# A change to a kernel

A Trainium2 kernel in raw Bass. Each change is traced through the code before it is run; then its result is given, and at the end why.

## The inputs

From the reference program:

~~~python
kernel_name = 'mk_seq_preln_d1_jaxref_r4_292138'
_drawn_inputs = setup_inputs
def setup_inputs(seed: int=0):
    np.random.seed(seed)
    _w = jnp.asarray
    def _L0_attn_setup():
        import jax, jax.numpy as jnp
        import numpy as np
        DIM = 256
        N_HEADS = 16
        HEAD_DIM = DIM // N_HEADS
        D_LATENT = 64
        B, T = (1, 1024)
        key = jax.random.key(seed)
        ks = jax.random.split(key, 6)
        s = 0.02
        return {'x': jax.random.normal(ks[0], (B, T, DIM), dtype=jnp.float32), 'W_DKV': jax.random.normal(ks[1], (DIM, D_LATENT), dtype=jnp.float32) * s, 'W_UK': jax.random.normal(ks[2], (D_LATENT, DIM), dtype=jnp.float32) * s, 'W_UV': jax.random.normal(ks[3], (D_LATENT, DIM), dtype=jnp.float32) * s, 'W_UQ': jax.random.normal(ks[4], (DIM, DIM), dtype=jnp.float32) * s, 'W_O': jax.random.normal(ks[5], (DIM, DIM), dtype=jnp.float32) * s}
    _L0_attn_in = _L0_attn_setup()
    def _L0_ffn_setup():
        import jax, jax.numpy as jnp
        import numpy as np
        D_MODEL = 256
        D_FF = 512
        NUM_EXPERTS = 8
        TOP_K = 2
        BATCH, SEQ = (2, 512)
        key = jax.random.key(seed)
        ks = jax.random.split(key, 5)
        s = 0.02
        x = jax.random.normal(ks[0], (BATCH, SEQ, D_MODEL), jnp.float32)
        Wr = jax.random.normal(ks[1], (D_MODEL, NUM_EXPERTS), jnp.float32) * s
        temp = jnp.ones((1,), jnp.float32)
        W1 = jax.random.normal(ks[2], (NUM_EXPERTS, D_MODEL, 2 * D_FF), jnp.float32) * s
        b1 = jnp.zeros((NUM_EXPERTS, 2 * D_FF), jnp.float32)
        W2 = jax.random.normal(ks[3], (NUM_EXPERTS, D_FF, D_MODEL), jnp.float32) * s
        b2 = jnp.zeros((NUM_EXPERTS, D_MODEL), jnp.float32)
        return {'x': x, 'Wr': Wr, 'temp': temp, 'W1': W1, 'b1': b1, 'W2': W2, 'b2': b2}
    _L0_ffn_in = _L0_ffn_setup()
    _d = {'L0_attn_x': _L0_attn_in['x'], 'L0_attn_W_DKV': _L0_attn_in['W_DKV'], 'L0_attn_W_UK': _L0_attn_in['W_UK'], 'L0_attn_W_UV': _L0_attn_in['W_UV'], 'L0_attn_W_UQ': _L0_attn_in['W_UQ'], 'L0_attn_W_O': _L0_attn_in['W_O'], 'L0_ffn_Wr': _L0_ffn_in['Wr'], 'L0_ffn_temp': _L0_ffn_in['temp'], 'L0_ffn_W1': _L0_ffn_in['W1'], 'L0_ffn_b1': _L0_ffn_in['b1'], 'L0_ffn_W2': _L0_ffn_in['W2'], 'L0_ffn_b2': _L0_ffn_in['b2']}
    _x0 = _d['L0_attn_x']
    _d['L0_attn_x'] = jax.random.normal(jax.random.fold_in(jax.random.key(seed), 1), (4, 1024, 256), dtype=_x0.dtype)
    del _x0
    return _d
def setup_inputs(seed=0):
    import zlib
    import numpy as np
    out = dict(_drawn_inputs(seed))
    spreads = {'L0_ffn_b1': (0.0, 0.8), 'L0_ffn_b2': (0.0, 0.8)}
    factors = {'L0_attn_W_DKV': 8.0,
     'L0_attn_W_UK': 8.0,
     'L0_attn_W_UV': 8.0,
     'L0_attn_W_UQ': 8.0,
     'L0_attn_W_O': 8.0,
     'L0_ffn_W1': 3.029,
     'L0_ffn_W2': 3.007}
    for name, (base, spread) in spreads.items():
        noise = np.random.default_rng([zlib.crc32(name.encode()), seed]).standard_normal(out[name].shape)
        drawn = base * np.exp(spread * noise) if base else spread * noise
        out[name] = jnp.asarray(drawn.astype(out[name].dtype))
    for name, factor in factors.items():
        out[name] = (out[name] * factor).astype(out[name].dtype)
    return out
~~~

## The kernel

This version passes the check below. Parts that the changes do not touch are left out, as marked.

~~~python
from contextlib import ExitStack
import concourse.bass as bass
from concourse import mybir
F32 = mybir.dt.float32
F32R = mybir.dt.float32r
BF16 = mybir.dt.bfloat16
I32 = mybir.dt.int32
ALU = mybir.AluOpType
ACT = mybir.ActivationFunctionType
AX = mybir.AxisListType
P = 128
BATCH, SEQ, D = 4, 1024, 256
NTOK = BATCH * SEQ
DC = D // P
LAT = 64
HEADS, HD = 16, 16
QUAD = 4
NQUAD = BATCH * HEADS // QUAD
CHUNK = 512
NCHUNK = NTOK // CHUNK
TPC = CHUNK // P
QT = SEQ // P
EPS = 1e-5
SCALE = HD ** -0.5
EXPERTS, TOP, FF = 8, 2, 512
FC = FF // P
PARTS = 2
ROW_TILE = 64
STACK = 3 * HD
# ... lines 30 to 33 left out
HALF = 512
PER_HALF = HALF // P
UNITS = QT + PER_HALF
PROB_BLOCKS = [(0, 0), (1, 0), (2, 0), (3, 0), (0, 1), (1, 1), (2, 1), (3, 1), (4, 1), (5, 1), (6, 1), (7, 1)]
MAX_BLOCKS = [(1, 0), (2, 0), (3, 0), (4, 0), (0, 0), (5, 0), (4, 1), (6, 0), (5, 1), (6, 1), (7, 0), (7, 1)]
# ... lines 39 to 41 left out
    j, half = PROB_BLOCKS[u]
    first = max(0, j * P - half * HALF)
    return j, half, first, HALF - first, j >= half * PER_HALF
def max_unit(u):
    i, half = MAX_BLOCKS[u]
# ... lines 47 to 59 left out
RING = 4
NM, NS = 3, 3
NP = 16
LEAD = UNITS + 4
LAG = 2
TURN = 2
TOTAL = NQUAD * UNITS
PER_QUAD = UNITS * QUAD
# ... lines 68 to 74 stand in the diff
GROUP_END = [max(k for k, group in enumerate(GROUP_OF) if group == n) for n in range(9)]
# ... lines 76 to 86 stand in the diff
def at_chunk(step, first, count):
# ... lines 88 to 100 stand in the diff
        if at_chunk(step, 0, CHUNK_STEPS):
# ... lines 102 to 104 left out
        if at_route(step, ADD_AT, 2 * PAIRS) and at_route(step, ADD_AT, 2 * PAIRS)[1] % 2 == 0:
            b, k = at_route(step, ADD_AT, 2 * PAIRS)
            groups.append((step, ("add", b, k // 2)))
        if at_route(step, NORMAL_AT, PAIRS):
# ... lines 109 to 116 stand in the diff
SLOT_TILES = (TOP * NTOK + EXPERTS * (P - 1)) // P
# ... lines 118 to 123 left out
OUT_ROWS = NTOK + P
def fused_phase(nc, dram, x, w_dkv, w_uk, w_uv, w_uq, w_o, w_r, temp, w1, w2, out, arena, tables_of):
    BIG = 3.0e38
# ... lines 127 to 129 left out
    for step in range(TOTAL + TURN + 1):
# ... lines 131 to 135 left out
    aux_at = {group: k for k, (_, group) in enumerate(aux_groups())}
    with ExitStack() as ctx:
        def sb(name, shape, dt=F32):
            return ctx.enter_context(nc.sbuf_tensor(name, shape, dt))
        def ps(name, shape, dt=F32):
            return ctx.enter_context(nc.psum_tensor(name, shape, dt))
        def sem(name):
            return ctx.enter_context(nc.semaphore(name))
        def several(make, n, name, *rest):
            return [make(f"{name}{p}", *rest) for p in range(n)]
        q_st = [stacks[:, w, :, :] for w in range(RING)]
# ... lines 147 to 150 left out
        ident = sb("b_ident", [P, P])
# ... lines 152 to 156 left out
        max_rows = several(sb, 2, "b_max_rows", [PARTS * HT, P])
        ctx_out = several(sb, 2, "b_ctx_out", [P, SEQ])
# ... lines 159 to 173 left out
        part = several(sb, 2, "a_part", [P, PARTS, CHUNK], F32R)
        v_out = several(sb, 2, "a_v", [P, 2, D])
        wo = sb("c_wo", [P, DC, D])
        wr = sb("c_wr", [P, DC, EXPERTS])
        temp_in = sb("c_temp", [P, 1])
        inv_temp = sb("c_inv_temp", [P, 1])
        den_in = sb("c_den_in", [P, P])
        inv_den = sb("c_inv_den", [P, P])
        spread = sb("c_spread", [P, DC, SEQ])
# ... lines 183 to 191 left out
        first_row = sb("c_first_row", [P, BT, ROW])
        second_row = sb("c_second_row", [P, BT, ROW])
# ... lines 194 to 197 left out
        order = sb("r_order", tokens)
        logits = sb("r_logits", tokens)
        rank = sb("r_rank", tokens)
        second = sb("r_second", tokens)
        one_hot = several(sb, 2, "r_one_hot", tokens)
        picked = sb("r_picked", tokens)
        top = several(sb, 2, "r_top", [P, BT])
        key = sb("r_key", [P, BT])
        gap = sb("r_gap", [P, BT])
        power = sb("r_power", [P, BT])
        total = sb("r_total", [P, BT])
        slot_f = sb("r_slot_f", [P, BT])
        slot = several(sb, 2, "r_slot", [P, TOP, BT], I32)
# ... lines 211 to 216 stand in the diff
        scan_ones = sb("r_scan_ones", [P, EXPERTS * BT])
        running = sb("r_running", [P, EXPERTS, BT])
        at_slot = sb("r_at_slot", [P, EXPERTS, BT])
        count = sb("r_count", [P, EXPERTS])
        start = sb("r_start", [P, EXPERTS])
        base = sb("r_base", [P, EXPERTS])
        region = sb("r_region", [P, EXPERTS])
# ... lines 224 to 234 left out
        max_ps = several(ps, NM, "b_max_ps", [P, HALF])
        prob_ps = several(ps, NS, "b_prob_ps", [P, HALF])
# ... lines 237 to 248 stand in the diff
        zeroed = sem("a_zeroed")
# ... lines 250 to 278 left out
        aux_ps_ok = sem("x_aux_ps_ok")
        aux_copied = sem("x_aux_copied")
# ... lines 281 to 291 left out
        rows_ok = sem("b_rows_ok")
        rows_in = several(sem, RING, "b_rows_in")
# ... lines 294 to 298 left out
        ctx_st = several(sem, 2, "b_ctx_st")
        small_in = sem("c_small_in")
# ... lines 301 to 303 left out
        inv_den_ok = sem("c_inv_den_ok")
        inv_st = sem("c_inv_st")
        spread_in = sem("c_spread_in")
# ... lines 307 to 313 left out
        xn2_ok = sem("c_xn2_ok")
        copy_ok = sem("c_copy_ok")
        gap_ok = sem("r_gap_ok")
        power_ok = sem("r_power_ok")
        chosen_ok = sem("r_chosen_ok")
        route_chain = sem("r_route_chain")
        slot_ok = sem("r_slot_ok")
# ... lines 321 to 326 stand in the diff
        late_stats_ok = sem("l_stats_ok")
# ... lines 328 to 339 left out
        def _(sp):
# ... lines 341 to 365 left out
            def load_stack(g):
                b, w = divmod(g, RING)
                if g >= RING:
                    sp.wait_ge(prob_sc_ok, PER_QUAD * (g - RING + 1))
                c, first = divmod(w * QUAD, P // HD)
                if b == 0:
                    sp.wait_ge(start_part_st[c], 16 * 4)
                elif w == 0:
                    for p in range(2):
                        sp.wait_ge(part_st[p], 16 * 2 * DC * b)
                for stack, parts, runs in ((q_st[w], dram["q_parts"], Q_RUNS), (k_st[w], dram["k_parts"], K_RUNS)):
                    rows = parts[c].rearrange("g (r j s) n -> s (g r) j n", r=HD, s=2)
                    for s in range(2):
                        for to, start, n in runs:
                            to += s * ROW_TILE
                            sp.dma_start(stack[to:to + n * HD, :, :].bitcast(F32),
                                         rows[s][start:start + n * HD, first // 2:first // 2 + QUAD // 2,
                                                 b * SEQ:(b + 1) * SEQ]).then_inc(stack_ok[w], 16)
            def load_v(g):
# ... lines 385 to 390 left out
                if g:
# ... lines 392 to 418 stand in the diff
            def spread_den(b):
                sp.wait_ge(inv_den_ok, b + 1)
                if b:
                    sp.wait_ge(heads_ok, 2 * DC * b)
                sp.dma_start(dram["inv"][b * HEADS:(b + 1) * HEADS, :].rearrange("h (t n) -> (h t) n", n=P),
                             inv_den[:]).then_inc(inv_st, 16)
                sp.wait_ge(inv_st, 16 * (b + 1))
                for c in range(DC):
                    first = b * HEADS + c * (P // HD)
                    sp.dma_start(spread[:, c, :], dram["inv"][first:first + P // HD, :].unsqueeze(1).to_broadcast(
                        [P // HD, HD, SEQ])).then_inc(spread_in, 16)
            def load_x2(b):
                if b:
                    sp.wait_ge(xn2_ok, BT * b)
                    sp.wait_ge(x2_st, 16 * b)
                sp.dma_start(x2[:], x[b * SEQ:(b + 1) * SEQ, :].rearrange("(t p) d -> p t d", p=P)).then_inc(
                    x2_in, 16)
# ... lines 436 to 459 left out
            for n in range(4):
# ... lines 461 to 469 stand in the diff
                for j in range(2 * DC):
# ... lines 471 to 474 left out
                if s == UNITS:
                    sp.wait_ge(pad_row_ok, 1)
                    sp.dma_start(out[NTOK:OUT_ROWS, :], pad_row[:, 0:D]).then_inc(spare_st, 16)
# ... lines 478 to 488 stand in the diff
                g, u = divmod(s - LEAD - LAG - UNITS - 1, UNITS)
                if u == 0 and 0 <= g < NQUAD:
                    store_ctx(g)
# ... lines 492 to 507 stand in the diff
                sp.dma_start(w2_sb[:, e, :, :], w2[e].rearrange("(f p) n -> p f n", p=P)).then_inc(w_in[e], 16)
            sp.wait_ge(late_x2_ok, PAIRS)
            sp.dma_start(out[LATE * SEQ:BATCH * SEQ, :].rearrange("(t p) d -> p t d", p=P), x2[:]).then_inc(x2_st, 16)
# ... lines 511 to 517 left out
        def _(pool):
# ... lines 519 to 589 left out
            def second_weights(b):
                pool.wait_ge(slot_ok, TOP * b + 1)
                if b:
                    pool.wait_ge(second_in_slot, 16 * BT * b)
                nc.gpsimd.tensor_copy(second_row[:, :, ROW_W], second_weight[b % 2][:]).then_inc(second_ok, 1)
                nc.gpsimd.tensor_copy(second_row[:, :, ROW_ID].bitcast(I32), token_id[b % 2][:]).then_inc(second_ok, 1)
            def scatter(b, n):
                k, t = divmod(n, BT)
                row, done = (first_row, first_in_slot) if k == 0 else (second_row, second_in_slot)
                if n == 0:
                    pool.wait_ge(xn2_ok, BT * (b + 1))
# ... lines 601 to 615 stand in the diff
                    nc.gpsimd.tensor_copy(
                        wuq_rh[:, d, m * P:(m + 1) * P].rearrange("p (r h) -> p r h", r=HD),
                        wuq[:, d, m * P:(m + 1) * P].rearrange("p (h r) -> p r h", r=HD)).then_inc(w_order_ok, 1)
# ... lines 619 to 622 left out
            for c in range(2):
                tiles_of = slice(c * TPC, (c + 1) * TPC)
# ... lines 625 to 631 stand in the diff
                    pool.wait_ge(var_ok, chunk - 1)
# ... lines 633 to 638 left out
                for t in range(PAIRS):
                    if at_route(s, ADD_AT + 2 * t + 2):
                        residual(at_route(s, ADD_AT + 2 * t + 2)[0], t)
                if at_route(s, NORMAL_AT - 2):
# ... lines 643 to 652 stand in the diff
                unit = s - LEAD
# ... lines 654 to 663 left out
        def _(dve):
            done = {norm_chain: 0, norm2_chain: 0, route_chain: 0}
            def then(ins, on):
                done[on] += 1
                ins.then_inc(on, 1)
                dve.wait_ge(on, done[on])
            def wide(ap, n=EXPERTS):
                return ap.unsqueeze(2).to_broadcast([P, ap.shape[1], n])
# ... lines 672 to 712 left out
            def invert(b):
                dve.wait_ge(den_in_ok, 16 * (b + 1))
                if b:
                    dve.wait_ge(inv_st, 16 * b)
                nc.vector.reciprocal(inv_den[:], den_in[:]).then_inc(inv_den_ok, 1)
# ... lines 718 to 749 left out
            def start_rest(n):
                dve.wait_ge(start_hi_ok, n + 1)
                nc.vector.tensor_tensor(start_part[n][:, 1, :].bitcast(F32R), start_ps[(6 + n) % 8][:],
                                        start_part[n][:, 0, :], ALU.subtract).then_inc(start_lo_ok, 1)
            def late_heads(k):
# ... lines 755 to 764 stand in the diff
                dve.wait_ge(late_proj_ok, t + 1)
# ... lines 766 to 783 left out
            def batch_norm(b):
# ... lines 785 to 832 stand in the diff
                    nc.vector.tensor_copy(slot[b % 2][:, k, :], slot_f[:]).then_inc(slot_ok, 1)
# ... lines 834 to 868 left out
            nc.vector.tensor_copy(start_ckvT[:, CHUNK:2 * CHUNK], start_ps[5][0:LAT, :]).then_inc(start_ckvT_ok[1], 1)
# ... lines 870 to 878 stand in the diff
                    combine(NQUAD - 1, s - TOTAL)
                if at_chunk(s, -7, 1):
                    chunk_norm(at_chunk(s, -7, 1)[0])
                if at_chunk(s, -3, 2):
# ... lines 883 to 890 stand in the diff
                if at_route(s, NORMAL_AT - 3):
                    batch_norm(at_route(s, NORMAL_AT - 3)[0])
                if at_route(s, NORMAL_AT - 1, 2):
# ... lines 894 to 906 stand in the diff
            for t in range(PAIRS):
# ... lines 908 to 910 left out
            for t in range(BT):
# ... lines 912 to 921 stand in the diff
# ... lines 922 to 945 left out
            def normal_copied(b, t):
                act.wait_ge(aux_ps_ok, aux_at["normal", b, t] + 1)
# ... lines 948 to 962 stand in the diff
                act.wait_ge(rows_ps_ok, g + 1)
# ... lines 964 to 969 stand in the diff
# ... lines 970 to 973 left out
            def aux_copies(s):
                if at_chunk(s, 0, CHUNK_STEPS) and at_chunk(s, 0, CHUNK_STEPS)[1] in GROUP_END:
                    project_copied(*at_chunk(s, 0, CHUNK_STEPS))
                if at_route(s, ADD_AT, 2 * PAIRS) and at_route(s, ADD_AT, 2 * PAIRS)[1] % 2:
                    b, k = at_route(s, ADD_AT, 2 * PAIRS)
# ... lines 979 to 984 stand in the diff
# ... lines 985 to 996 left out
            def late_turned(t):
                act.wait_ge(late_xT_ps_ok, t + 1)
                nc.scalar.activation(normalT[:, 2 * t:2 * t + 2, :, :].rearrange("p t c n -> p (t c n)"),
                                     late_ps[t][:], ACT.Copy).then_inc(late_xnT_ok[0], 1)
            act.dma_start(wuq, w_uq.rearrange("(c p) n -> p c n", p=P)).then_inc(w_order_in, 16)
# ... lines 1002 to 1007 stand in the diff
            nc.scalar.activation(start_ckvT[:, 0:CHUNK], start_ps[4][0:LAT, :], ACT.Copy).then_inc(start_ckvT_ok[0], 1)
# ... lines 1009 to 1012 left out
# ... lines 1013 to 1027 stand in the diff
                    if q == 2:
# ... lines 1029 to 1037 stand in the diff
                if place[item] < NM:
# ... lines 1039 to 1152 left out
            def counts(b):
                pe.wait_ge(aux_copied, aux_at["count", b])
                pe.wait_ge(chosen_ok, b + 1)
# ... lines 1156 to 1161 stand in the diff
                if at_route(s, ADD_AT, 2 * PAIRS):
                    heads_added(*at_route(s, ADD_AT, 2 * PAIRS))
                if at_route(s, NORMAL_AT, PAIRS):
# ... lines 1165 to 1172 stand in the diff
                    for t in range(TPC):
# ... lines 1174 to 1197 left out
            def start_values(n):
                pe.wait_ge(start_lo_ok, n + 1)
                for i in range(2):
                    t = 2 * n + i
# ... lines 1202 to 1207 stand in the diff
                    for c in range(DC):
# ... lines 1209 to 1231 left out
            for n in range(4):
# ... lines 1233 to 1240 stand in the diff
                for q in range(QUAD):
                    n = s * QUAD + q
                    if s < TOTAL:
# ... lines 1244 to 1253 stand in the diff
                late_normal(t)
# ... lines 1255 to 1259 left out
def expert_phase(nc, dram, arena, b_dram, tables_of, out):
    with ExitStack() as ctx:
        def sb(name, shape, dt=F32):
            return ctx.enter_context(nc.sbuf_tensor(name, shape, dt))
        def ps(name, shape, dt=F32):
            return ctx.enter_context(nc.psum_tensor(name, shape, dt))
        def sem(name):
            return ctx.enter_context(nc.semaphore(name))
        U, B = SLOT_UNROLL, ROW_BUFS
# ... lines 1269 to 1272 left out
        ident = sb("e_ident", [P, P])
# ... lines 1274 to 1286 left out
        rows_ok = [sem(f"e_rows_ok{n}") for n in range(B)]
# ... lines 1288 to 1322 left out
        def _(sp):
            for e in range(EXPERTS):
# ... lines 1325 to 1330 stand in the diff
                sp.sem_inc(w_ready, 1)
# ... lines 1332 to 1466 left out
def build(nc, x, w_dkv, w_uk, w_uv, w_uq, w_o, w_r, temp, w1, b1, w2, b2, out):
    dram = {
        "q_parts": nc.dram_tensor("q_parts", [DC, PARTS, P, NTOK], F32).ap(),
# ... lines 1470 to 1506 left out
~~~

## The check

Each version is built for the chip and then run in the instruction-level simulator with its race detector on. The run must end, and the outputs must be finite and agree with the reference within bounds. A version can fail by a data race, a semaphore race, a deadlock, NaN or inf, wrong values, a read of memory that it has not written, or a refusal by the build. The simulator fills memory that was never written with NaN and refuses most reads of bytes that still belong to an earlier tile. The race detector takes semaphore waits and drains, with what follows from them, as order. Queue order serves between TensorE's matmuls and transposes, except in the row-tile case below; on another engine it does not order a compute instruction's write after an earlier compute instruction's read, whatever the distance. It also counts as data races, when nothing orders them, two engines on one PSUM bank and 32-partition quadrant, reads included; two matmuls from different row tiles of one tiling mode into one bank and quadrant; and two Pool instructions in which different Q7 cores both read or both write the same 16 partitions, the cores being counted from each operand's start partition. A wait on an engine's compute instruction covers its earlier compute instructions. Most reads of SBUF or PSUM bytes last written under another tensor's name are refused, padding included.

## Change 1, to the kernel above

~~~diff
--- before.py
+++ after.py
@@ -68,7 +68,8 @@
 PERIOD = PER_QUAD
 COMBINE_STEPS = 3
 HT = QUAD * QT
-CHUNK_AT = [7, 19]
+CHUNK_AT = [7, 20]
+FIRST_CHUNK_AT = [17, 29]
 CHUNK_STEPS = 12
 GROUP_OF = [0, 1, 2, 2, 3, 3, 4, 4, 5, 6, 7, 8]
 TURN_GROUPS, LATENT_GROUP, QK_GROUP, V_GROUP = DC, 2, 3, 7
@@ -76,11 +77,13 @@
 SPLIT_AT = [6, 8, 9, 10]
 BT = SEQ // P
 PAIRS = BT // 2
-HEADS_AT, ADD_AT, NORMAL_AT = 27, 32, 44
-ROUTER_AT, COUNT_AT, SCATTER_AT = 48, 52, 55
+LOAD_AT, INVERT_AT, SPREAD_AT, HEADS_AT, ADD_AT, NORMAL_AT = 20, 23, 24, 28, 32, 44
+ROUTER_AT, CHOOSE_AT, COUNT_AT, SCATTER_AT = 48, 50, 67, 75
+CHOOSE_STEPS, FIND_STEPS = 9, 6
 LATE = BATCH - 1
 LAST = BATCH * PERIOD + 24
 START_PARTS = 3
+START_BUSY = 4
 def turned_at(step):
     g, u = divmod(step - TURN, UNITS)
     return g - 1 if u == 0 and 1 <= g <= NQUAD else None
@@ -88,13 +91,19 @@
     period, slot = divmod(step - first, PERIOD)
     if 0 <= period and period + 1 < BATCH:
         for i in range(2):
-            k = slot - CHUNK_AT[i]
+            k = slot - (CHUNK_AT if period else FIRST_CHUNK_AT)[i]
             if 0 <= k < count:
                 return 2 * (period + 1) + i, k
     return None
 def at_route(step, first, count=1):
     batch, k = divmod(step - first - PERIOD, PERIOD)
     return (batch, k) if 0 <= batch < LATE and k < count else None
+def at_count(step, first, count=1):
+    batch, k = divmod(step - first - PERIOD, PERIOD)
+    if 0 <= batch < LATE - 1 and k < count:
+        return batch, k
+    k = step - first + COUNT_AT - CHOOSE_AT - CHOOSE_STEPS - PERIOD * LATE
+    return (LATE - 1, k) if 0 <= k < count else None
 def aux_groups():
     groups = []
     for step in range(LAST):
@@ -109,8 +118,8 @@
             groups.append((step, ("normal", *at_route(step, NORMAL_AT, PAIRS))))
         if at_route(step, ROUTER_AT):
             groups.append((step, ("router", at_route(step, ROUTER_AT)[0])))
-        if at_route(step, COUNT_AT):
-            groups.append((step, ("count", at_route(step, COUNT_AT)[0])))
+        if at_count(step, COUNT_AT):
+            groups.append((step, ("count", at_count(step, COUNT_AT)[0])))
     return groups + [(LAST, ("router", LATE)), (LAST, ("count", LATE))]
 REGION = NTOK + P
 ROW_W, ROW_ID, ROW = D, D + 1, D + 2
@@ -211,6 +220,7 @@
         token_f = sb("r_token_f", [P, BT])
         token_id = several(sb, 2, "r_token_id", [P, BT], I32)
         second_weight = several(sb, 2, "r_second_weight", [P, BT])
+        counted = sb("r_counted", [P, 2 * EXPERTS * BT])
         chosen = sb("r_chosen", [P, EXPERTS, BT], BF16)
         before = sb("r_before", [P, P], BF16)
         ones = sb("r_ones", [P, P], BF16)
@@ -237,12 +247,14 @@
         acc_ps = ps("b_acc_ps", [P, HALF])
         aux_ps = ps("x_aux_ps", [P, HALF])
         start_ps = max_ps + prob_ps + [acc_ps, aux_ps]
-        late_ps = max_ps + prob_ps[0:1]
+        late_spread_ps = max_ps + prob_ps[0:1]
+        late_ps = prob_ps[1:3] + max_ps[0:2]
+        spread_to = spread[:].rearrange("p c (t n) -> p c t n", n=P)
         logit_ps = aux_ps[:, 0:EXPERTS * BT].rearrange("p (t e) -> p t e", t=BT)
         prefix_flat = aux_ps[:, 0:EXPERTS * BT]
         total_flat = aux_ps[:, EXPERTS * BT:2 * EXPERTS * BT]
-        prefix_ps = prefix_flat.rearrange("p (e t) -> p e t", t=BT)
-        total_ps = total_flat.rearrange("p (e t) -> p e t", t=BT)
+        prefix = counted[:, 0:EXPERTS * BT].rearrange("p (e t) -> p e t", t=BT)
+        per_tile = counted[:, EXPERTS * BT:2 * EXPERTS * BT]
         w_order_in = sem("a_w_order_in")
         w_project_in = sem("a_w_project_in")
         w_order_ok = sem("a_w_order_ok")
@@ -321,6 +333,10 @@
         first_in_slot = sem("r_first_in_slot")
         second_in_slot = sem("r_second_in_slot")
         second_ok = sem("r_second_ok")
+        den_st = several(sem, 2, "c_den_st")
+        late_zero_ok = sem("l_zero_ok")
+        late_const_ok = sem("l_const_ok")
+        late_spread_ok = sem("l_spread_ok")
         late_heads_ok = sem("l_heads_ok")
         late_proj_ok = sem("l_proj_ok")
         late_x2_ok = sem("l_x2_ok")
@@ -392,27 +408,20 @@
                     sp.wait_ge(v_aug_ok, g)
                 sp.dma_start(v_in[:], dram["v"].rearrange("(b t p) d -> b p t d", b=BATCH, p=P)[
                     b, :, :, w * QUAD * HD:(w + 1) * QUAD * HD]).then_inc(v_in_ok, 16)
-            def load_max_rows(g):
-                w = g % RING
-                sp.wait_ge(rows_ok, g + 1)
-                for n in range(PARTS):
-                    for s in range(2):
-                        to = s * ROW_TILE + STACK + n
-                        of = n * HT + s * HT // 2
-                        sp.dma_start(q_st[w][to:to + 1, :, :].bitcast(F32).rearrange("o j (t n) -> o (j t) n", n=P),
-                                     max_rows[g % 2][of:of + HT // 2, :]).then_inc(rows_in[w], 16)
             def store_ctx(g):
                 sp.wait_ge(acc_out[1], g + 1)
                 sp.dma_start(dram["den"][g * QUAD:(g + 1) * QUAD, :],
-                             ctx_out[g % 2][1:P:2 * HD, :]).then_inc(ctx_st[g % 2], 16)
+                             ctx_out[g % 2][1:P:2 * HD, :]).then_inc(den_st[g % 2], 16)
                 sp.dma_start(dram["ctx"][g], ctx_out[g % 2][:]).then_inc(ctx_st[g % 2], 16)
             def load_heads(b):
                 for p in range(2):
-                    sp.wait_ge(ctx_st[p], 32 * RING // 2 * (b + 1))
+                    sp.wait_ge(den_st[p], 16 * RING // 2 * (b + 1))
                 sp.dma_start(den_in[:], dram["den"][b * HEADS:(b + 1) * HEADS, :].rearrange(
                     "h (t n) -> (h t) n", n=P)).then_inc(den_in_ok, 16)
                 if b:
                     sp.wait_ge(aux_ps_ok, aux_at["router", b - 1] + 1)
+                for p in range(2):
+                    sp.wait_ge(ctx_st[p], 16 * RING // 2 * (b + 1))
                 context = dram["ctx"].rearrange("g (q s) n -> s (g q) n", s=2)[0]
                 sp.dma_start(heads[:], context[b * D:(b + 1) * D, :].rearrange("(c p) n -> p c n", p=P)).then_inc(
                     heads_in, 16)
@@ -461,9 +470,6 @@
                 store_start_v(n)
             load_x(2)
             load_v(0)
-            sp.dma_start(wo[:], w_o.rearrange("(c p) n -> p c n", p=P)).then_inc(small_in, 16)
-            sp.dma_start(wr[:], w_r.rearrange("(c p) n -> p c n", p=P)).then_inc(small_in, 16)
-            sp.dma_start(temp_in[:], temp.rearrange("(o n) -> o n", o=1).to_broadcast([P, 1])).then_inc(small_in, 16)
             for s in range(LAST):
                 if at_chunk(s, -12, 1) and at_chunk(s, -12, 1)[0] > 2:
                     load_x(at_chunk(s, -12, 1)[0])
@@ -478,11 +484,9 @@
                     for n in range(SPARE):
                         first = EXPERTS * REGION + n * P
                         sp.dma_start(dram["rows"][first:first + P, :], pad_row[:]).then_inc(spare_st, 16)
-                if turned_at(s - 1) is not None:
-                    load_max_rows(turned_at(s - 1))
-                g, u = divmod(s + UNITS, UNITS)
-                if u == 0 and 0 < g < NQUAD:
-                    load_stack(g)
+                for g in range(1, NQUAD):
+                    if s == g * UNITS - (5 if g == RING else UNITS):
+                        load_stack(g)
                 g, u = divmod(s + 3, UNITS)
                 if u == 0 and 0 < g < NQUAD:
                     load_v(g)
@@ -492,16 +496,17 @@
                 g, u = divmod(s - LEAD - LAG - UNITS - 1, UNITS)
                 if u == 0 and NQUAD - RING <= g < NQUAD - 1:
                     free_stack(g)
-                if at_route(s, HEADS_AT - 6):
-                    load_heads(at_route(s, HEADS_AT - 6)[0])
-                if at_route(s, HEADS_AT - 2):
-                    spread_den(at_route(s, HEADS_AT - 2)[0])
-                    load_x2(at_route(s, HEADS_AT - 2)[0])
+                if at_route(s, LOAD_AT):
+                    load_heads(at_route(s, LOAD_AT)[0])
+                if at_route(s, SPREAD_AT):
+                    spread_den(at_route(s, SPREAD_AT)[0])
+                if at_route(s, LOAD_AT + 2):
+                    load_x2(at_route(s, LOAD_AT + 2)[0])
                 if at_route(s, ADD_AT + 12):
                     store_x2(at_route(s, ADD_AT + 12)[0])
-            load_x2(LATE)
+                if s == LATE * PERIOD + PERIOD + 2:
+                    load_x2(LATE)
             load_heads(LATE)
-            spread_den(LATE)
             free_stack(NQUAD - 1)
             sp.wait_ge(pv_ok, TOTAL)
             for e in range(EXPERTS):
@@ -601,15 +606,25 @@
                 elif t == 0:
                     pool.wait_ge(slot_ok, TOP * (b + 1))
                     pool.wait_ge(second_ok, 2 * (b + 1))
-                    pool.wait_ge(copy_ok, 2 * (b + 1))
+                    pool.wait_ge(copy_ok, PAIRS * (b + 1))
                 to = bass.IndirectOffsetOnAxis(ap=slot[b % 2][:, k, t:t + 1], axis=0)
                 nc.gpsimd.indirect_dma_start(out=dram["rows"], out_offset=to, in_=row[:, t, :],
                                              in_offset=None).then_inc(done, 16)
+            def late_constant():
+                per_chunk = P // HD
+                nc.gpsimd.memset(spread[:], 0.0).then_inc(late_zero_ok, 1)
+                pool.wait_ge(late_zero_ok, 1)
+                nc.gpsimd.affine_select(out=spread_to.rearrange("p c t (h r) -> p c t h r", r=HD),
+                                        in_=spread_to.rearrange("p c t (h r) -> p c t h r", r=HD),
+                                        compare_op=ALU.not_equal, fill=1.0, base=0,
+                                        pattern=[[-BT * per_chunk, DC], [-1, BT], [-BT, per_chunk], [0, HD]],
+                                        channel_multiplier=1).then_inc(late_const_ok, 1)
             nc.gpsimd.memset(ident[:], 0.0).then_inc(zeroed, 1)
             nc.gpsimd.memset(minus_half[:], -0.5).then_inc(zeroed, 1)
             pool.wait_ge(zeroed, 2)
             nc.gpsimd.affine_select(out=ident[:], in_=ident[:], compare_op=ALU.not_equal, fill=1.0, base=0,
                                     pattern=[[-1, P]], channel_multiplier=1).then_inc(ident_ok, 1)
+            constants()
             pool.wait_ge(w_order_in, 32)
             for d in range(DC):
                 for m in range(DC):
@@ -625,7 +640,6 @@
                 pool.wait_ge(start_var_ok, c + 1)
                 inverse_root(c, mean_var2[:, tiles_of, 1], var_eps2[:, tiles_of], rstd2[:, tiles_of],
                              newton2[:, tiles_of], start_chain, start_rstd_ok)
-            constants()
             for s in range(LAST):
                 if at_chunk(s, -6, 1):
                     chunk = at_chunk(s, -6, 1)[0]
@@ -643,10 +657,12 @@
                     b = at_route(s, NORMAL_AT - 2)[0]
                     pool.wait_ge(var2_ok, b + 1)
                     inverse_root(b, mean_var2[:, :, 1], var_eps2[:], rstd2[:], newton2[:], rstd2_chain, rstd2_ok)
-                if at_route(s, SCATTER_AT - 1):
-                    second_weights(at_route(s, SCATTER_AT - 1)[0])
-                if at_route(s, SCATTER_AT, TOP * BT):
-                    scatter(*at_route(s, SCATTER_AT, TOP * BT))
+                if at_count(s, SCATTER_AT - 1):
+                    second_weights(at_count(s, SCATTER_AT - 1)[0])
+                if at_count(s, SCATTER_AT, TOP * BT):
+                    scatter(*at_count(s, SCATTER_AT, TOP * BT))
+                if s == LATE * PERIOD + HEADS_AT + 2 * DC + 4:
+                    late_constant()
                 g, u = divmod(s - PER_HALF * 2, UNITS)
                 if u == 0 and 0 <= g < NQUAD:
                     v_copy(g)
@@ -755,10 +771,9 @@
                 half, c = divmod(k, DC)
                 if k == 0:
                     dve.wait_ge(heads_in, 16 * BATCH)
-                    dve.wait_ge(spread_in, 16 * DC * BATCH)
+                dve.wait_ge(late_spread_ok, k + 1)
                 tile = heads[:, c, half * CHUNK:(half + 1) * CHUNK]
-                nc.vector.tensor_tensor(tile, tile, spread[:, c, half * CHUNK:(half + 1) * CHUNK],
-                                        ALU.mult).then_inc(late_heads_ok, 1)
+                nc.vector.tensor_tensor(tile, tile, late_spread_ps[k][:], ALU.mult).then_inc(late_heads_ok, 1)
             def late_residual(t):
                 if t == 0:
                     dve.wait_ge(x2_in, 16 * BATCH)
@@ -785,48 +800,66 @@
                 for t in range(BT):
                     last = nc.vector.bn_aggr(mean_var2[:, t, :], stats2[:, t, :])
                 last.then_inc(var2_ok, 1)
-            def best(k, values):
-                then(nc.vector.tensor_reduce(top[k][:], values[:], AX.X, ALU.max), route_chain)
-                then(nc.vector.tensor_tensor(rank[:], values[:], wide(top[k][:]), ALU.is_equal), route_chain)
-                then(nc.vector.tensor_tensor(rank[:], rank[:], order[:], ALU.mult), route_chain)
-                then(nc.vector.tensor_reduce(key[:], rank[:], AX.X, ALU.max), route_chain)
-                then(nc.vector.tensor_tensor(one_hot[k][:], order[:], wide(key[:]), ALU.is_equal), route_chain)
-            def choose_first(b):
-                dve.wait_ge(aux_ps_ok, aux_at["router", b] + 1)
-                nc.vector.tensor_scalar(logits[:], logit_ps, inv_temp[:, 0:1], None, ALU.mult).then_inc(aux_copied, 1)
-                dve.wait_ge(aux_copied, aux_at["router", b] + 1)
-                best(0, logits)
-            def choose_second(b):
-                then(nc.vector.tensor_scalar(second[:], one_hot[0][:], -BIG, BIG / 2, ALU.mult, ALU.add), route_chain)
-                then(nc.vector.tensor_tensor(second[:], second[:], logits[:], ALU.min), route_chain)
-                best(1, second)
-                nc.vector.tensor_tensor(chosen[:].rearrange("p e t -> p t e"), one_hot[0][:], one_hot[1][:],
-                                        ALU.add).then_inc(chosen_ok, 1)
-                nc.vector.tensor_tensor(gap[:], top[1][:], top[0][:], ALU.subtract).then_inc(gap_ok, 1)
-                then(nc.vector.tensor_tensor(base[:], region[:], start[:], ALU.add), route_chain)
-            def weigh(b):
-                dve.wait_ge(power_ok, b + 1)
-                then(nc.vector.tensor_scalar(total[:], power[:], 1.0, None, ALU.add), route_chain)
-                then(nc.vector.reciprocal(total[:], total[:]), route_chain)
-                nc.vector.tensor_copy(first_row[:, :, ROW_W], total[:])
-                nc.vector.tensor_copy(first_row[:, :, ROW_ID].bitcast(I32), token_f[:])
-                nc.vector.tensor_tensor(second_weight[b % 2][:], power[:], total[:], ALU.mult)
-                nc.vector.tensor_copy(token_id[b % 2][:], token_f[:])
-                then(nc.vector.tensor_scalar(token_f[:], token_f[:], float(SEQ), None, ALU.add), route_chain)
-            def find_slots(b):
-                index = aux_at["count", b]
-                dve.wait_ge(aux_ps_ok, index + 1)
-                then(nc.vector.tensor_tensor_scan(running[:].rearrange("p e t -> p (e t)"), scan_ones[:],
-                                                  total_flat, 0.0, ALU.mult, ALU.add), route_chain)
-                then(nc.vector.tensor_tensor(at_slot[:], running[:], total_ps, ALU.subtract), route_chain)
-                then(nc.vector.tensor_tensor(count[:], running[:, :, BT - 1], at_slot[:, :, 0], ALU.subtract),
-                     route_chain)
-                then(nc.vector.tensor_tensor(base[:], base[:], at_slot[:, :, 0], ALU.subtract), route_chain)
-                then(nc.vector.tensor_tensor(at_slot[:], at_slot[:], wide(base[:], BT), ALU.add), route_chain)
-                nc.vector.tensor_tensor(at_slot[:], at_slot[:], prefix_ps, ALU.add).then_inc(aux_copied, 1)
-                dve.wait_ge(aux_copied, index + 1)
-                then(nc.vector.tensor_tensor(start[:], start[:], count[:], ALU.add), route_chain)
-                for k in range(TOP):
+            def best(k, values, part):
+                if part == 0:
+                    then(nc.vector.tensor_reduce(top[k][:], values[:], AX.X, ALU.max), route_chain)
+                    then(nc.vector.tensor_tensor(rank[:], values[:], wide(top[k][:]), ALU.is_equal), route_chain)
+                else:
+                    then(nc.vector.tensor_tensor(rank[:], rank[:], order[:], ALU.mult), route_chain)
+                    then(nc.vector.tensor_reduce(key[:], rank[:], AX.X, ALU.max), route_chain)
+                    then(nc.vector.tensor_tensor(one_hot[k][:], order[:], wide(key[:]), ALU.is_equal), route_chain)
+            def choose(b, part):
+                if part == 0:
+                    dve.wait_ge(aux_ps_ok, aux_at["router", b] + 1)
+                    nc.vector.tensor_scalar(logits[:], logit_ps, inv_temp[:, 0:1], None, ALU.mult).then_inc(
+                        aux_copied, 1)
+                    dve.wait_ge(aux_copied, aux_at["router", b] + 1)
+                elif part == 1:
+                    best(0, logits, 0)
+                elif part == 2:
+                    best(0, logits, 1)
+                elif part == 3:
+                    then(nc.vector.tensor_scalar(second[:], one_hot[0][:], -BIG, BIG / 2, ALU.mult, ALU.add),
+                         route_chain)
+                    then(nc.vector.tensor_tensor(second[:], second[:], logits[:], ALU.min), route_chain)
+                elif part == 4:
+                    best(1, second, 0)
+                elif part == 5:
+                    best(1, second, 1)
+                elif part == 6:
+                    nc.vector.tensor_tensor(chosen[:].rearrange("p e t -> p t e"), one_hot[0][:], one_hot[1][:],
+                                            ALU.add).then_inc(chosen_ok, 1)
+                    nc.vector.tensor_tensor(gap[:], top[1][:], top[0][:], ALU.subtract).then_inc(gap_ok, 1)
+                    then(nc.vector.tensor_tensor(base[:], region[:], start[:], ALU.add), route_chain)
+                elif part == 7:
+                    dve.wait_ge(power_ok, b + 1)
+                    then(nc.vector.tensor_scalar(total[:], power[:], 1.0, None, ALU.add), route_chain)
+                    then(nc.vector.reciprocal(total[:], total[:]), route_chain)
+                else:
+                    nc.vector.tensor_copy(first_row[:, :, ROW_W], total[:])
+                    nc.vector.tensor_copy(first_row[:, :, ROW_ID].bitcast(I32), token_f[:])
+                    nc.vector.tensor_tensor(second_weight[b % 2][:], power[:], total[:], ALU.mult)
+                    nc.vector.tensor_copy(token_id[b % 2][:], token_f[:])
+                    then(nc.vector.tensor_scalar(token_f[:], token_f[:], float(SEQ), None, ALU.add), route_chain)
+            def find_slots(b, part):
+                if part == 0:
+                    dve.wait_ge(aux_copied, aux_at["count", b] + 1)
+                    then(nc.vector.tensor_tensor_scan(running[:].rearrange("p e t -> p (e t)"), scan_ones[:],
+                                                      per_tile, 0.0, ALU.mult, ALU.add), route_chain)
+                    then(nc.vector.tensor_tensor(at_slot[:].rearrange("p e t -> p (e t)"),
+                                                 running[:].rearrange("p e t -> p (e t)"), per_tile,
+                                                 ALU.subtract), route_chain)
+                elif part == 1:
+                    then(nc.vector.tensor_tensor(count[:], running[:, :, BT - 1], at_slot[:, :, 0], ALU.subtract),
+                         route_chain)
+                    then(nc.vector.tensor_tensor(base[:], base[:], at_slot[:, :, 0], ALU.subtract), route_chain)
+                elif part == 2:
+                    then(nc.vector.tensor_tensor(at_slot[:], at_slot[:], wide(base[:], BT), ALU.add), route_chain)
+                    then(nc.vector.tensor_tensor(at_slot[:], at_slot[:], prefix, ALU.add), route_chain)
+                elif part == 3:
+                    then(nc.vector.tensor_tensor(start[:], start[:], count[:], ALU.add), route_chain)
+                else:
+                    k = part - 4
                     then(nc.vector.tensor_tensor(picked[:], one_hot[k][:], at_slot[:].rearrange("p e t -> p t e"),
                                                  ALU.mult), route_chain)
                     then(nc.vector.tensor_reduce(slot_f[:], picked[:], AX.X, ALU.add), route_chain)
@@ -870,9 +903,10 @@
             for n in range(8):
                 start_rest(n)
             dve.wait_ge(const_ok, ROUTE_CONSTS)
-            dve.wait_ge(small_in, 48)
-            then(nc.vector.reciprocal(inv_temp[:], temp_in[:]), route_chain)
             for s in range(LAST):
+                if s == PERIOD:
+                    dve.wait_ge(small_in, 48)
+                    then(nc.vector.reciprocal(inv_temp[:], temp_in[:]), route_chain)
                 if s < TOTAL:
                     maxima(s)
                 elif s < TOTAL + COMBINE_STEPS:
@@ -883,8 +917,8 @@
                     chunk, k = at_chunk(s, -3, 2)
                     normalise(chunk, 2 * k)
                     normalise(chunk, 2 * k + 1)
-                if at_route(s, HEADS_AT - 3):
-                    invert(at_route(s, HEADS_AT - 3)[0])
+                if at_route(s, INVERT_AT):
+                    invert(at_route(s, INVERT_AT)[0])
                 for t in range(PAIRS):
                     if at_route(s, ADD_AT + 2 * t + 3):
                         statistics(at_route(s, ADD_AT + 2 * t + 3)[0], t)
@@ -894,13 +928,10 @@
                     b, k = at_route(s, NORMAL_AT - 1, 2)
                     for t in range(k * PAIRS, (k + 1) * PAIRS):
                         normalise2(b, t)
-                if at_route(s, ROUTER_AT + 2):
-                    choose_first(at_route(s, ROUTER_AT + 2)[0])
-                if at_route(s, ROUTER_AT + 3):
-                    choose_second(at_route(s, ROUTER_AT + 3)[0])
-                if at_route(s, COUNT_AT + 1):
-                    weigh(at_route(s, COUNT_AT + 1)[0])
-                    find_slots(at_route(s, COUNT_AT + 1)[0])
+                if at_route(s, CHOOSE_AT, CHOOSE_STEPS):
+                    choose(*at_route(s, CHOOSE_AT, CHOOSE_STEPS))
+                if at_count(s, COUNT_AT + 1, FIND_STEPS):
+                    find_slots(*at_count(s, COUNT_AT + 1, FIND_STEPS))
             invert(LATE)
             for k in range(2 * DC):
                 late_heads(k)
@@ -912,10 +943,10 @@
                 normalise2(LATE, t)
             late_turned(1)
             late_turned(3)
-            choose_first(LATE)
-            choose_second(LATE)
-            weigh(LATE)
-            find_slots(LATE)
+            for part in range(CHOOSE_STEPS):
+                choose(LATE, part)
+            for part in range(FIND_STEPS):
+                find_slots(LATE, part)
             tables()
         @block.scalar
         def _(act):
@@ -948,15 +979,17 @@
                 nc.scalar.activation(normalT[:, 2 * t:2 * t + 2, :, :].rearrange("p t c n -> p (t c n)"), aux_ps[:],
                                      ACT.Copy).then_inc(aux_copied, 1)
             def second_copy(b, k):
-                act.wait_ge(xn2_ok, BT * (b + 1))
-                if b:
-                    act.wait_ge(second_in_slot, 16 * BT * b)
-                half = slice(k * PAIRS, (k + 1) * PAIRS)
-                nc.scalar.activation(second_row[:, half, 0:D], first_row[:, half, 0:D], ACT.Copy).then_inc(copy_ok, 1)
+                if k == 0:
+                    act.wait_ge(xn2_ok, BT * (b + 1))
+                    if b:
+                        act.wait_ge(second_in_slot, 16 * BT * b)
+                pair = slice(2 * k, 2 * k + 2)
+                nc.scalar.activation(second_row[:, pair, 0:D], first_row[:, pair, 0:D], ACT.Copy).then_inc(copy_ok, 1)
             def acc_copy(g, half):
                 act.wait_ge(pv_ok, g * UNITS + HALF_DONE[half])
                 if g >= 2 and half == 0:
-                    act.wait_ge(ctx_st[g % 2], 32 * (g // 2))
+                    act.wait_ge(ctx_st[g % 2], 16 * (g // 2))
+                    act.wait_ge(den_st[g % 2], 16 * (g // 2))
                 nc.scalar.activation(ctx_out[g % 2][:, half * HALF:(half + 1) * HALF], acc_ps[:],
                                      ACT.Copy).then_inc(acc_out[half], 1)
             def rows_copy(g):
@@ -964,6 +997,18 @@
                 if g >= 2:
                     act.wait_ge(rows_in[(g - 2) % RING], 32 * PARTS * ((g - 2) // RING + 1))
                 nc.scalar.activation(max_rows[g % 2][:], turned_ps(g)[0:PARTS * HT, :], ACT.Copy).then_inc(rows_ok, 1)
+            def load_max_rows(g):
+                w = g % RING
+                act.wait_ge(rows_ok, g + 1)
+                for n in range(PARTS):
+                    for s in range(2):
+                        to = s * ROW_TILE + STACK + n
+                        of = n * HT + s * HT // 2
+                        act.dma_start(q_st[w][to:to + 1, :, :].bitcast(F32).rearrange("o j (t n) -> o (j t) n", n=P),
+                                      max_rows[g % 2][of:of + HT // 2, :]).then_inc(rows_in[w], 16)
+            def count_copied(b):
+                act.wait_ge(aux_ps_ok, aux_at["count", b] + 1)
+                nc.scalar.activation(counted[:], aux_ps[:, 0:2 * EXPERTS * BT], ACT.Copy).then_inc(aux_copied, 1)
             def exponential(n):
                 width = prob_unit(prob_at(n)[0] % UNITS)[3]
                 act.wait_ge(prob_sc_ok, n + 1)
@@ -979,6 +1024,8 @@
                     proj_copied(b, k // 2)
                 if at_route(s, NORMAL_AT, PAIRS):
                     normal_copied(*at_route(s, NORMAL_AT, PAIRS))
+                if at_count(s, COUNT_AT):
+                    count_copied(at_count(s, COUNT_AT)[0])
             def power_of(b):
                 act.wait_ge(gap_ok, b + 1)
                 nc.scalar.activation(power[:], gap[:], ACT.Exp).then_inc(power_ok, 1)
@@ -1002,6 +1049,9 @@
             act.dma_start(wuk, w_uk).then_inc(w_order_in, 16)
             act.dma_start(wdkv[:], w_dkv.rearrange("(c p) n -> p c n", p=P)).then_inc(w_project_in, 16)
             act.dma_start(wuv[:], w_uv).then_inc(w_project_in, 16)
+            act.dma_start(wo[:], w_o.rearrange("(c p) n -> p c n", p=P)).then_inc(small_in, 16)
+            act.dma_start(wr[:], w_r.rearrange("(c p) n -> p c n", p=P)).then_inc(small_in, 16)
+            act.dma_start(temp_in[:], temp.rearrange("(o n) -> o n", o=1).to_broadcast([P, 1])).then_inc(small_in, 16)
             for c in range(2):
                 start_turned(c)
             act.wait_ge(start_ckv_ps_ok, 1)
@@ -1013,15 +1063,16 @@
             for s in range(LAST):
                 if turned_at(s) is not None:
                     rows_copy(turned_at(s))
+                    load_max_rows(turned_at(s))
                 g, u = divmod(s - LEAD, UNITS)
                 if u == LAG and 0 < g <= NQUAD:
                     acc_copy(g - 1, 1)
                 if u == HALF_DONE[0] + LAG and 0 <= g < NQUAD:
                     acc_copy(g, 0)
-                if at_route(s, COUNT_AT):
-                    power_of(at_route(s, COUNT_AT)[0])
-                if at_route(s, NORMAL_AT + 5, 2):
-                    second_copy(*at_route(s, NORMAL_AT + 5, 2))
+                if at_route(s, CHOOSE_AT + 6):
+                    power_of(at_route(s, CHOOSE_AT + 6)[0])
+                if at_route(s, NORMAL_AT + 5, PAIRS):
+                    second_copy(*at_route(s, NORMAL_AT + 5, PAIRS))
                 for q in range(QUAD):
                     if 0 <= s - LEAD < TOTAL:
                         exponential((s - LEAD) * QUAD + q)
@@ -1029,9 +1080,10 @@
                         aux_copies(s)
             late_turned(0)
             late_turned(2)
-            for k in range(2):
+            for k in range(PAIRS):
                 second_copy(LATE, k)
             power_of(LATE)
+            count_copied(LATE)
         @block.tensor
         def _(pe):
             def bank_free(item):
@@ -1156,6 +1208,8 @@
                 flat = chosen[:].rearrange("p e t -> p (e t)")
                 nc.tensor.matmul(prefix_flat, before[:], flat, start=True, stop=True)
                 nc.tensor.matmul(total_flat, ones[:], flat, start=True, stop=True).then_inc(aux_ps_ok, 1)
+            def keep_busy():
+                nc.tensor.matmul(aux_ps[:], ident[:], wo[:].rearrange("p c n -> p (c n)"), start=True, stop=True)
             def aux(s):
                 if at_chunk(s, 0, CHUNK_STEPS):
                     project(*at_chunk(s, 0, CHUNK_STEPS))
@@ -1165,8 +1219,10 @@
                     normal_turned(*at_route(s, NORMAL_AT, PAIRS))
                 if at_route(s, ROUTER_AT, 2):
                     router(*at_route(s, ROUTER_AT, 2))
-                if at_route(s, COUNT_AT):
-                    counts(at_route(s, COUNT_AT)[0])
+                if at_count(s, COUNT_AT):
+                    counts(at_count(s, COUNT_AT)[0])
+                if s < LEAD:
+                    keep_busy()
             def start_turn(c):
                 pe.wait_ge(start_xn_ok, c + 1)
                 for d in range(DC):
@@ -1202,6 +1258,15 @@
                     last = nc.tensor.matmul(start_ps[(6 + n) % 8][:, i * D:(i + 1) * D],
                                             start_ckvT[:, t * P:(t + 1) * P], wuv[:], start=True, stop=True)
                 last.then_inc(start_v_ps_ok, 1)
+            def late_spread(k):
+                half, c = divmod(k, DC)
+                if k == 0:
+                    pe.wait_ge(inv_den_ok, BATCH)
+                    pe.wait_ge(late_const_ok, 1)
+                for t in range(TPC):
+                    last = nc.tensor.matmul(late_spread_ps[k][:, t * P:(t + 1) * P],
+                                            spread_to[:, c, half * TPC + t, :], inv_den[:], start=True, stop=True)
+                last.then_inc(late_spread_ok, 1)
             def late_add(t):
                 pe.wait_ge(late_heads_ok, (2 * t * P // CHUNK + 1) * DC)
                 for i in range(2):
@@ -1233,8 +1298,10 @@
                 start_values(n)
             pe.wait_ge(start_lo_ok, 8)
             pe.wait_ge(start_v_ok, 4)
+            pe.wait_ge(small_in, 48)
+            for n in range(START_BUSY):
+                keep_busy()
             pe.wait_ge(const_ok, ROUTE_CONSTS)
-            pe.wait_ge(small_in, 48)
             for s in range(LAST):
                 if turned_at(s) is not None:
                     max_rows_transposed(turned_at(s))
@@ -1244,10 +1311,11 @@
                         max_scores(n)
                     if 0 <= s - LEAD < TOTAL:
                         prob_scores(n - LEAD * QUAD)
-                    if q == 1:
-                        aux(s)
+                aux(s)
                 if 0 <= s - LEAD - LAG < TOTAL:
                     products(s - LEAD - LAG)
+            for k in range(2 * DC):
+                late_spread(k)
             for t in range(PAIRS):
                 late_add(t)
             for t in range(PAIRS):
@@ -1325,6 +1393,8 @@
                 for n in range(2):
                     sp.dma_start(bias[n][:, e, :], b_dram[n][e:e + 1, :].to_broadcast(
                         [P, b_dram[n].shape[1]])).then_inc(bias_in[e], 16)
+                if e == 0:
+                    sp.wait_ge(rows_ok[0], 16)
             for e in range(EXPERTS):
                 sp.wait_ge(w_in[e], 32)
                 sp.wait_ge(bias_in[e], 32)
~~~

### Trace

1. Hunks in order.
- Constants: `CHUNK_AT`, `FIRST_CHUNK_AT`, route times, `COUNT_AT = 67`, `SCATTER_AT = 75`, and a new `at_count`.
- `aux_groups`: the count group now goes by `at_count`.
- Buffers: new SBUF `counted`; `late_spread_ps` and a reordered `late_ps`; views `spread_to`, `prefix`, `per_tile`.
- Semaphores: `den_st`, `late_zero_ok`, `late_const_ok`, `late_spread_ok`.
- SP: `load_max_rows` leaves, `store_ctx` increments are split, small loads leave, and `load_stack(4)`, `load_heads`, `spread_den`, `load_x2` are retimed.
- Pool: `copy_ok` count, `late_constant`, earlier `constants()`, and second weights and scatters by `at_count`.
- DVE: late heads read PSUM; `choose` and `find_slots` are cut into parts.
- ACT: `second_copy` by pairs, `load_max_rows`, `count_copied`, small loads.
- PE: `keep_busy`, `late_spread`, and `aux(s)` after the q loop.
- Expert phase: one SP wait on `rows_ok[0]`.

2. Base numbers. `QT` = 8, `PER_HALF` = 4, `UNITS` = 12, `PERIOD` = 48, `TOTAL` = 192, `LEAD` = 16, `LAST` = 4*48+24 = 216. Loops named `range(LAST)` run steps 0 to 215.

3. Do aux groups collide? Chunks 2 and 3 take steps 17–28 and 29–40. Later periods use slots 7–18 and 20–31. Adds use 32–39, normals 44–47, the router slots 0–1 of the next period, and count 67-48 = slot 19. Slot 19 lies between the two chunks. These are disjoint, and `aux_groups` keeps one order.

4. `keep_busy` writes all 512 columns of `aux_ps` from `ident` and `wo`. Its first read of `wo` follows `pe.wait_ge(small_in, 48)`. The start users of `aux_ps` are passed by the waits on `start_lo_ok` 8 and `start_v_ok` 4. In the loop it runs at steps 0–15, before the first chunk group at 17. The turned rows' bank is left out (`turned_ps`); it has no entry in `aux_groups`.

5. `aux(s)` moved after q = 3. ACT asks for its copy at `q == 2`. Can they block each other? With three prob banks, PE's fourth score needs only an exponential that ACT issues before the copy. No cycle shows.

6. `load_max_rows` on ACT: is the write into `q_st[w]` ordered after readers of stack g-4? ACT has passed `prob_sc_ok` for that stack's exponentials long before step 12g+14, and `rows_copy` waits for `rows_ps_ok`. `rows_in[w]` still gains 64 per stack, matching `32 * PARTS`.

7. `load_stack(4)` moves from step 36 to 43 and waits for part stores of chunk 3. Its splits run at 29+10 = 39 at the latest. The storing offsets are left out; the store loop precedes `load_stack` in a step, so a few steps of slack remain.

8. `ctx_st` and `den_st`: each parity gains 16 per store and two stores per batch. `16 * RING // 2 * (b + 1)` = 32(b+1) matches. `acc_copy` at g waits for 16*(g//2) on both, the stores up to g-2.

9. `count_copied`: ACT reads `aux_ps[:, 0:128]` after `aux_ps_ok`, and `counted` is [P,128]. `find_slots` waits `aux_copied` at index+1. Overwriting `counted` for the next batch follows `chosen_ok`, issued by DVE after its earlier waited `find_slots` chain.

10. `second_copy`: four pair copies per batch, with `PAIRS * (b + 1)` awaited by scatter. The counts match.

11. `late_constant` at step 144+28+4+4 = 180 clears `spread`, which the Pool heads products read at 172–175. Is that write ordered? `residual(2, 1)` at 180 precedes it and relies on ACT's projection copy at 179. By then ACT is past unit 163's first exponentials; with 16 prob buffers those need products of unit 159, whose mask follows the heads products in Pool's stream. The exact waits are left out, so this rests partly on unseen lines.

12. Now the last `at_count` batch, LATE-1 = 2. For a given `first`, `k = step - first + 67 - 50 - 9 - 144 = step - first - 136`.
- Count (first 67): step 203.
- `find_slots` (first 68, six parts): 204–209.
- `second_weights` (first 74): 210.
- Scatter (first 75, 16 trips): 211–226.
`choose` for batch 2 runs at 194–202, with part 6 at 200, so count at 203 is ready.

13. Does the Pool loop reach step 226? The line is `for s in range(LAST):`, ending at 215. So `scatter(2, n)` is issued for n = 0..4 only. In the old code `at_route(s, SCATTER_AT, ...)` with 55 gave 199–214, all 16 inside. The unchanged lines after the loop cannot have held batch 2's scatters, since the old loop had already issued them all; their text is left out.
For batches 0 and 1 the scatters run at 123–138 and 171–186, complete.

14. Consequence. `divmod(n, BT)` makes n = 8..15 the second rows, the only increments of `second_in_slot`. Batch 2 issues none of them, so the semaphore rests at 2*8*16 = 256. After its loop ACT runs `second_copy(LATE, 0)`, which holds `act.wait_ge(second_in_slot, 16 * BT * b)` = 16*8*3 = 384.

15. Could the late batch's own scatters lift it to 384? `scatter(LATE, 8)` first does `pool.wait_ge(copy_ok, PAIRS * (b + 1))` = 16. Only `second_copy` increments `copy_ok`; batches 0–2 give 12. ACT waits for Pool and Pool waits for ACT. The missing `first_in_slot` increments (5 of 8 issued) would also stall any wait for free first rows, a line left out.

16. The remaining late code: `late_spread` puts a 512-column product in each of four banks, and DVE reads one PSUM operand with one SBUF operand, legal for VectorE by the Trainium skill's PSUM page. `affine_select` fill 1.0 selects partition = 64c + t + 8h, matching the (h t) rows of `inv_den`. `late_ps` moves to banks that `late_spread` partly shares; `late_add` waits for `late_heads_ok`, but the full per-bank order is in left-out lines. The expert wait on `rows_ok[0]` depends on left-out row loads.

17. Weighing. Steps 7 and 11 leave possible faults on unseen lines. Steps 13–15 give a shortage on every schedule: eleven scatters fall past `LAST`, and ACT's wait for 384 cannot be met. The forecast is a hang at the late second copy.

Verdict before the run: it deadlocks (chance of passing: 7 in 100).

### Result

The version deadlocked.

~~~text
DeadlockException: Deadlock detected!
simulate(): machine quiescent with 51 timeline(s) still parked — deadlock:
  core 0 I-11177: parked on SemWait { wait: SyncWait { sync_type: semaphore, id: 190, ant_name: Some("c_xn2_ok"), wait_mode: sem_ge_imm, wait_value: Some(26), wait_reg: None }, receive_overhead_ns: 29 }
  core 0 I-1396
~~~

## Trying a fix

Steps 13 to 15 found this shortage. In the cut message, I-11177 awaits `c_xn2_ok` at 26 = 3*8+2, the first late pair. DVE's late normalisation likely waits, on a left-out line, for `first_in_slot` 384; only 336 arrives. `LAST` must cover `scatter` through step 226.

~~~diff
--- before.py
+++ after.py
@@ -82,5 +82,5 @@
 CHOOSE_STEPS, FIND_STEPS = 9, 6
 LATE = BATCH - 1
-LAST = BATCH * PERIOD + 24
+LAST = LATE * PERIOD + CHOOSE_AT + CHOOSE_STEPS - COUNT_AT + SCATTER_AT + TOP * BT
 START_PARTS = 3
 START_BUSY = 4
~~~

`LAST` becomes 144+50+9-67+75+16 = 227, so all 16 scatters of batch 2 are issued and both slot semaphores can reach 384. The printed guards on chunks, routes, units and quads stay false in the eleven added steps, so no other printed work appears. The remaining risks are the order of `late_constant` after the last reads of `spread`, the expert wait on `rows_ok[0]`, and guards on left-out lines. Chance of passing: 80 in 100.

The patched version passed the check.

The run confirms that the longer loops remove the deadlock; the patched version was not run on a chip. The patch cures the fault, since every scatter of batch 2 is now issued, and it gives up no part of the change, though the other `range(LAST)` loops lengthen too. With the old `LAST`, a smaller `SCATTER_AT` alone would have to be at most 64, which is ahead of the count at `COUNT_AT = 67`, whose slots the scatters need (not run). That DVE waits on `first_in_slot` remains a guess at a left-out line.

## Why change 1 failed

The rule comes from the code: a wait cannot be met by increments that are never issued. Before the change `SCATTER_AT` was 55 under `at_route`, so the third batch's sixteen scatters fell on steps 199 to 214, inside a loop that ends at 215. The change moved them later and left `LAST` as it was. A chip would wait forever too (not run).

The trace in hindsight. The forecast was right, and step 13 decided it.

The place of the stall was wrong. Step 17's "a hang at the late second copy" is not where it stops: `c_xn2_ok` is below 26, so PE is parked in `late_normal(0)` and ACT in `late_turned(0)`, at its wait for `late_xT_ps_ok`, ahead of `second_copy(LATE, 0)` and the wait in step 14. Step 15's cycle between `second_in_slot` and `copy_ok` would bind only later; its closing remark on `first_in_slot` names the likelier first stall, on a left-out line.

Steps 4, 7, 11 and 16 rested partly on left-out lines. The patched version keeps those parts and passed, which settles their doubts for the simulator.

To carry over. When work inside a bounded step loop is moved later, compute the last trip of its last batch and compare it with the loop's end. Then check which later waits need the increments of trips that fall outside.
